# A change to a kernel

A Trainium2 kernel in raw Bass. Each change is traced through the code before it is run; then its result is given, and at the end why.

## The inputs

The reference program's inputs, by name, type and shape:

~~~text
L0_attn_x: float32 [4, 1024, 256]
L0_attn_miu_x: float32 [1, 1, 256]
L0_attn_lam: float32 [5, 1, 1, 256]
L0_attn_A: float32 [256, 160]
L0_attn_Bp: float32 [5, 32, 256]
L0_attn_td_miu: float32 [1, 1, 256]
L0_attn_tdA: float32 [256, 64]
L0_attn_tdB: float32 [64, 256]
L0_attn_u: float32 [4, 64]
L0_attn_Wk: float32 [256, 256]
L0_attn_Wv: float32 [256, 256]
L0_attn_Wr: float32 [256, 256]
L0_attn_Wo: float32 [256, 256]
L0_attn_Wg1: float32 [256, 160]
L0_attn_Wg2: float32 [160, 256]
L0_attn_gamma: float32 [256]
L0_attn_beta: float32 [256]
L0_ffn_Wr: float32 [256, 8]
L0_ffn_br: float32 [8]
L0_ffn_W1: float32 [8, 256, 512]
L0_ffn_b1: float32 [8, 512]
L0_ffn_W2: float32 [8, 512, 256]
L0_ffn_b2: float32 [8, 256]
~~~

## The kernel

This version passes the check below. Parts that the changes do not touch are left out, as marked.

~~~python
from contextlib import ExitStack
import numpy as np
import concourse.bass as bass
from concourse import mybir
F32 = mybir.dt.float32
F32R = mybir.dt.float32r
I32 = mybir.dt.int32
U32 = mybir.dt.uint32
ALU = mybir.AluOpType
ACT = mybir.ActivationFunctionType
AX = mybir.AxisListType
P = 128
NB, T, C = 4, 1024, 256
TOK = NB * T
CC = C // P
HEAD = 64
H2 = P // HEAD
NT = TOK // P
NCH = T // P
HID, E = 512, 8
HC = HID // P
LORA, NS = 32, 5
GR = NS * LORA
TDR = 64
GROUPS = CC * H2
EPS_LN = 1e-5
EPS_GN = 1e-5 * GROUPS
LEAF = 32
LEVELS = [0, 1, 2, 4, 8, 16]
UB = NB // 2
UN = UB * P
NU = 2 * NCH
FT = (TOK + E * (P - 1)) // P
FPT = FT // (NCH - 1)
MX, TDM, UU, LAM = [CC * n for n in range(4)]
NVEC = LAM + CC * NS
IDN, TRI, ONE = 0, P, 2 * P
NCONST = 3 * P
RANK8 = 0
TILE_AT = RANK8 + E * NT
TILE_NO = TILE_AT + E * NT
IOTA = TILE_NO + FT * (E - 1)
ROW = IOTA + P
SPARE = ROW + NT
NROUTE = SPARE + FT
CODES = NS * TOK
COLS = CC * UN
CHUNK_TOT = sum(COLS // B for B in (1, 2, 4, 8, 16, 32, 64))
NLEV = len(LEVELS)
NPAIR = NLEV + 2
LSTEP = 512 // (CC * UB)
NGROW = 7
NJ = 2 * NB
TC5 = NS * P
CSN, CRN = 64, 64
def seq(u, c):
    return 2 * c + u
def nth(u, c, n):
    return 2 * n + u + 1 if c == 0 else 5 * seq(u, c) + n + 1
def program(nc, io):
    with ExitStack() as ctx:
        def sb(name, shape, dt=F32):
            return ctx.enter_context(nc.sbuf_tensor(name, shape, dt))
        xnT = sb("xnT", [P, CC, NB, T + 1])
        w1 = sb("w1", [P, E * CC * HID])
        w2 = sb("w2", [P, E * HC * C])
        b1c = sb("b1c", [P, E * HC])
        bst = sb("bst", [P, NS, C], F32R)
        tdA = sb("tdA", [P, CC, TDR])
        tdB = sb("tdB", [TDR, C])
        wk, wr, wv, wo = (sb(n, [P, CC, C]) for n in ("wk", "wr", "wv", "wo"))
        wg1 = sb("wg1", [P, CC, GR])
        wg2 = sb("wg2", [P, 2, C])
        vec = sb("vec", [P, NVEC])
        gab = sb("gab", [P, 2, C])
        con = sb("con", [P, NCONST])
        msk = sb("msk", [P, len(LEVELS), LEAF], U32)
        brr = sb("brr", [P, E])
        S = sb("S", [P, 2, UB * CC, P])
        slot = sb("slot", [P, NT], I32)
        place = sb("place", [P, 2, NT], I32)
        placef = sb("placef", [P, 2, NT])
        src_row = sb("src_row", [P, FT], I32)
        dst_row = sb("dst_row", [P, FT], I32)
        spare = sb("spare", [P, FT])
        prob = sb("prob", [P, NT])
        expert = sb("expert", [1, FT], I32)
        small = sb("small", [P, 96])
        cd = sb("cd", [P, 2, NS, UN])
        mix = sb("mix", [P, 3, CC, UB, P])
        ba = sb("ba", [P, CC, UB, P])
        R = sb("R", [P, 2, CC, UB, P])
        K = sb("K", [P, 2, CC, UB, P])
        D = sb("D", [P, 2, 2 * CC * UN])
        V = sb("V", [P, 2, UB, C])
        tg = sb("tg", [P, 2, 2, UN])
        tw = sb("tw", [TDR, UN])
        AT = sb("AT", [P, 2, H2, CC, UB, P])
        AP_ = sb("AP_", [P, H2, CC, UB, LEAF])
        Ku = sb("Ku", [P, CC, UB, P])
        sq = sb("sq", [P, UB, C])
        yn = sb("yn", [P, UB, C])
        z = sb("z", [P, UB, C])
        Kt, zT = yn, sq
        res = sb("res", [P, 2, UB, C])
        xs = sb("xs", [P, 2, C])
        xsT = sb("xsT", [P, CC, P])
        hs = sb("hs", [P, HID])
        hsT = sb("hsT", [P, HC, P])
        ys = sb("ys", [P, 2, C])
        b2t = sb("b2t", [P, 2, C])
        gn2 = sb("gn2", [P, 2, UB * GROUPS])
        gv, gy = (gn2[:, n, :] for n in range(2))
        PS = [ctx.enter_context(nc.psum_tensor(f"PS{n}", [P, 512], F32)) for n in range(4)]
        YB = ctx.enter_context(nc.psum_tensor("YB", [P, 1024], F32))
        G = PS[0:2]
        FA, FB = PS[2], PS[3]
        LL = ctx.enter_context(nc.psum_tensor("LL", [P, 1024], F32))
        L = [LL[:, 0:512], LL[:, 512:1024]]
        pairs = LL[:, :].rearrange("p (g n) -> p g n", n=LSTEP)
        Y, BB = YB[:, 0:512], YB[:, 512:1024]
        xn_d = nc.dram_tensor("xn_d", [1 + TOK, C], F32, kind="Internal").ap()
        ys_d = nc.dram_tensor("ys_d", [1 + TOK + FT * P, C], F32, kind="Internal").ap()
        cdh_d = nc.dram_tensor("cdh_d", [LORA, CODES], F32, kind="Internal").ap()
        cdl_d = nc.dram_tensor("cdl_d", [LORA, CODES], F32, kind="Internal").ap()
        at_d = nc.dram_tensor("at_d", [TOK, C], F32, kind="Internal").ap()
        s = {n: ctx.enter_context(nc.semaphore("s_" + n)) for n in (
            "c1 c2 w x0 x1 x2 x3 x4 x5 x6 x7 xk ch0 ch1 cl0 cl1 z_pool omx bn ag ve rs nm xna xnd tr tc sc lg xx hm h hi lo "
            "ls bst wvc ew1 ew2 "
            "step exp cnt slot ohp inv srow drow ex "
            "cr0 cr1 "
            "ba mm m x tA tw tB d km k vm v rm r gm tg "
            "ku lev a gr big spread "
            "kT kt y sq S_dec sm S_new gg va gv gy yg ym yb z zt zc om res0 res1 o st0 st1 "
            "xs0 xs1 b20 b21 fxt fx fhm fhc fht fh fym fy ys0 ys1 "
            "fg0 fg1 fg2 fg3 fa0 fa1 fa2 fa3 fs fl out").split()}
        def cvec(col, cc):
            return vec[:, col + cc:col + cc + 1]
        def flat(a):
            return a.rearrange("p b n -> p (b n)")
        def flat4(a):
            return a.rearrange("p c b n -> p (c b n)")
        def heads(a):
            return a.rearrange("p (g i) -> p g i", i=HEAD)
        def bcast(a, n):
            return a.rearrange("p (g o) -> p g o", o=1).broadcast_to([a.shape[0], a.shape[1], n])
        ident = con[:, IDN:IDN + P]
        aT = AT[:, 0].rearrange("p h c b n -> p (h c b n)")
# ... lines 149 to 174 left out
        def xrow(j, shift):
            return xnT[:, :, j // 2, 512 * (j % 2) + shift:512 * (j % 2) + shift + 512]
        def moments_of(j):
            h = j % 2
            return (small[:, 64 * h:64 * h + 24].rearrange("p (t k) -> p t k", t=4),
                    small[:, 24 + 12 * h:32 + 12 * h].rearrange("p (t k) -> p t k", t=4),
                    small[:, 32 + 12 * h:36 + 12 * h], small[:, 88 + 4 * h:92 + 4 * h])
        def pair_of(j):
            return G if j % 2 == 0 else [FA, FB]
        def kept(d, j, t):
            return d[:, TC5 * (4 * j + t):TC5 * (4 * j + t + 1)]
        def xunit(u, c, shift):
            return xnT[:, :, UB * u:UB * (u + 1), c * P + shift:c * P + shift + P]
        def mixture(u, c, n):
            if (u, c) == (1, 0):
                return (yn, z, sq)[n % 3][:, :, :].rearrange("p b n -> p (b n)").rearrange("p (c b n) -> p c b n", c=CC, b=UB)
            return mix[:, n % 3, :, :, :]
        def mixed_in(u, c, n, cc):
            return mixture(u, c, n)[:, cc, :, :].rearrange("p b n -> p (b n)")
        def steps(u, c):
            if (u, c) == (1, 0):
                return xs[:, :, :].rearrange("p t c -> p (t c)").rearrange("p (c b n) -> p c b n", c=CC, b=UB)
            return ba[:, :, :, :]
        def totals(u, B):
            at = 0 if B == 1 else sum(COLS // b for b in (1, 2, 4, 8, 16, 32, 64) if b < B)
            return D[:, u, at:at + COLS // B]
        USE = {n: i for i, n in enumerate(("m0", "m1", "tw", "m2", "d", "k", "m3", "v", "m4", "r", "tg"))}
        def bank(u, c, name):
            return [FA, FB][USE[name] % 2] if (u, c) == (1, 0) else G[(USE[name] + u) % 2]
        def setup_done(eng):
            eng.wait_ge(s["sc"], NJ)
            eng.wait_ge(s["hm"], NJ)
            eng.wait_ge(s["h"], NJ)
            eng.wait_ge(s["hi"], NJ)
            eng.wait_ge(s["lo"], NJ)
            eng.wait_ge(s["ls"], 1)
        def tensor_program(pe):
            def ln_transpose(j):
                pe.wait_ge(s["xna"], j + 1)
                pe.wait_ge(s["xnd"], j + 1)
                if j == 0:
                    pe.wait_ge(s["c1"], 80)
                elif j > 1:
                    pe.wait_ge(s["sc"], j - 1)
                for cc in range(CC):
                    for t in range(4):
                        i1 = pe.transpose(pair_of(j)[cc][:, P * t:P * (t + 1)], xtok[:, 4 * j + t, cc * P:(cc + 1) * P], ident)
                i1.then_inc(s["tr"])
            def ln_logits(j):
                pe.wait_ge(s["tc"], j + 1)
                for t in range(4):
                    n = 4 * j + t
                    for cc in range(CC):
                        i1 = pe.matmul(L[0][:, n * E:(n + 1) * E], xrow(j, 1)[:, cc, t * P:(t + 1) * P], wrt[:, cc, :], start=(cc == 0), stop=(cc == 1))
                i1.then_inc(s["lg"])
            def ln_codes(j):
                pe.wait_ge(s["xx"], j + 1)
                if j:
                    pe.wait_ge(s["h"], j)
                for g in range(NS):
                    for cc in range(CC):
                        for t in range(4):
                            i1 = pe.matmul(YB[LORA * t:LORA * (t + 1), g * P:(g + 1) * P], wA[:, cc, LORA * g:LORA * (g + 1)],
                                           xxb[j % 2][:, cc, t * P:(t + 1) * P], start=(cc == 0), stop=(cc == 1), tile_position=(0, LORA * t))
                i1.then_inc(s["hm"])
            def counts():
                oh = flat(res[:, 0, :, :])[:, 256:512]
                pe.wait_ge(s["step"], 8)
                pe.matmul(FA[:, 0:NT * E], con[:, TRI:TRI + P], oh, start=True, stop=True)
                pe.matmul(FB[:, 0:NT * E], con[:, ONE:ONE + P], oh, start=True, stop=True).then_inc(s["cnt"])
            def rows_of_tiles(g):
                pe.wait_ge(s["slot"], 6)
                pe.wait_ge(s["ohp"], g + 1)
                for t in range(8 * g, 8 * g + 8):
                    i1 = pe.matmul(Y[:, 0:FT], at_row[:, t, :], at_tile[:, t, :], start=(t == 0), stop=(t == NT - 1))
                if g == 3:
                    i1.then_inc(s["inv"])
            def mixed(u, c, n):
                q = seq(u, c)
                if n == 0:
                    pe.wait_ge(s[f"cr{u}"], CRN * (c + 1))
                    if q > 1:
                        pe.wait_ge(s["r"], q)
                    elif q:
                        pe.wait_ge(s["step"], 9)
                elif n == 1:
                    if q > 1:
                        pe.wait_ge(s["tg"], q)
                elif n == 2:
                    pe.wait_ge(s["m"], nth(u, c, 1))
                elif n == 3:
                    pe.wait_ge(s["d"], q + 1)
                else:
                    pe.wait_ge(s["m"], nth(u, c, 3))
                bk = bank(u, c, f"m{n}")
                for cc in range(CC):
                    i1 = pe.matmul(bk[:, cc * UN:(cc + 1) * UN], bst[:, n, cc * P:(cc + 1) * P], cd[:, u, n, :].bitcast(F32R), start=True, stop=True)
                i1.then_inc(s["mm"])
            def decay_down(u, c):
                q = seq(u, c)
                pe.wait_ge(s["x"], nth(u, c, 0))
                pe.wait_ge(s["m"], nth(u, c, 0))
                bk = bank(u, c, "tw")
                for cc in range(CC):
                    i1 = pe.matmul(bk[0:TDR, 0:UN], tdA[:, cc, :], mixed_in(u, c, 0, cc), start=(cc == 0), stop=(cc == 1))
                i1.then_inc(s["tA"])
            def decay_up(u, c):
                q = seq(u, c)
                pe.wait_ge(s["tw"], q + 1)
                bk = bank(u, c, "d")
                for cc in range(CC):
                    i1 = pe.matmul(bk[:, cc * UN:(cc + 1) * UN], tdB[:, cc * P:(cc + 1) * P], tw[:, :], start=True, stop=True)
                i1.then_inc(s["tB"])
            def project(u, c, name, w, n):
                for co in range(CC):
                    for cc in range(CC):
                        i1 = pe.matmul(bank(u, c, name)[:, co * UN:(co + 1) * UN], w[:, cc, co * P:(co + 1) * P], mixed_in(u, c, n, cc), start=(cc == 0), stop=(cc == 1))
                return i1
            def key(u, c):
                q = seq(u, c)
                pe.wait_ge(s["x"], nth(u, c, 1))
                pe.wait_ge(s["m"], nth(u, c, 2))
                project(u, c, "k", wk, 1).then_inc(s["km"])
            def value(u, c):
                q = seq(u, c)
                pe.wait_ge(s["x"], nth(u, c, 2))
                pe.wait_ge(s["k"], q + 1)
                bk = bank(u, c, "v")
                for b in range(UB):
                    for cc in range(CC):
                        i1 = pe.matmul(bk[:, b * C:(b + 1) * C], mixture(u, c, 2)[:, cc, b, :], wv[:, cc, :], start=(cc == 0), stop=(cc == 1))
                i1.then_inc(s["vm"])
            def receptance(u, c):
                q = seq(u, c)
                pe.wait_ge(s["x"], nth(u, c, 3))
                pe.wait_ge(s["v"], q + 1)
                project(u, c, "r", wr, 3).then_inc(s["rm"])
            def gate_down(u, c):
                q = seq(u, c)
                pe.wait_ge(s["x"], nth(u, c, 4))
                pe.wait_ge(s["m"], nth(u, c, 4))
                bk = bank(u, c, "tg")
                for k, (m0, m1) in enumerate(((0, P), (P, GR))):
                    for cc in range(CC):
                        i1 = pe.matmul(bk[0:m1 - m0, k * UN:(k + 1) * UN], wg1[:, cc, m0:m1], mixed_in(u, c, 4, cc), start=(cc == 0), stop=(cc == 1))
                i1.then_inc(s["gm"])
            def level(u, c, li):
# ... lines 322 to 332 left out
                for cc in range(CC):
                    for b in range(UB):
                        for k in range(P // LEAF):
                            at = slice(LEAF * k, LEAF * (k + 1))
                            for h in range(H2):
                                rows = slice(HEAD * h, HEAD * (h + 1))
                                now = R[rows, u, cc, b, at]
                                if li:
                                    B = LEVELS[li]
# ... lines 342 to 361 left out
            def key_back(u, c):
                q = seq(u, c)
                pe.wait_ge(s["gr"], NGROW * (q + 1))
                if q:
                    pe.wait_ge(s["o"], q)
                for b in range(UB):
                    for cc in range(CC):
                        i1 = pe.transpose(BB[:, b * C + cc * P:b * C + (cc + 1) * P], K[:, u, cc, b, :], ident)
                i1.then_inc(s["kT"])
# ... lines 371 to 389 left out
            def state(u, c):
                pe.wait_ge(s["kt"], seq(u, c) + 1)
                for b in range(UB):
                    for cc in range(CC):
                        for h in range(H2):
                            g = b * CC + cc
                            i1 = pe.matmul(BB[HEAD * h:HEAD * (h + 1), g * HEAD:(g + 1) * HEAD],
                                           Kt[:, b, cc * P + HEAD * h:cc * P + HEAD * (h + 1)], V[:, u, b, cc * P + h * HEAD:cc * P + (h + 1) * HEAD],
                                           start=True, stop=True, tile_position=(0, HEAD * h))
                i1.then_inc(s["sm"])
            def gate_up(u, c):
                q = seq(u, c)
                pe.wait_ge(s["tg"], q + 1)
                pe.wait_ge(s["S_new"], q + 1)
                for b in range(UB):
                    pe.matmul(BB[:, b * C:(b + 1) * C], tg[:, u, 0, b * P:(b + 1) * P], wg2[:, 0, :], start=True, stop=False)
                    i1 = pe.matmul(BB[:, b * C:(b + 1) * C], tg[0:GR - P, u, 1, b * P:(b + 1) * P], wg2[0:GR - P, 1, :], start=False, stop=True)
                i1.then_inc(s["gg"])
            def gated_back(u, c):
                pe.wait_ge(s["z"], seq(u, c) + 1)
                for b in range(UB):
                    for cc in range(CC):
                        i1 = pe.transpose(Y[:, b * C + cc * P:b * C + (cc + 1) * P], z[:, b, cc * P:(cc + 1) * P], ident)
                i1.then_inc(s["zt"])
            def output(u, c):
                pe.wait_ge(s["zc"], seq(u, c) + 1)
                for b in range(UB):
                    for cc in range(CC):
                        i1 = pe.matmul(BB[:, b * C:(b + 1) * C], zT[:, b, cc * P:(cc + 1) * P], wo[:, cc, :], start=(cc == 0), stop=(cc == 1))
                i1.then_inc(s["om"])
            number = {}
            def tokens(f):
                pe.wait_ge(s[f"xs{f % 2}"], 16 * (f // 2 + 1))
                if f == 0:
                    pe.wait_ge(s["ex"], 1)
                    pe.wait_ge(s["r"], 2)
                    pe.wait_ge(s["tg"], 2)
                else:
                    pe.wait_ge(s["fh"], f)
                for cc in range(CC):
                    i1 = pe.transpose(FA[:, cc * P:(cc + 1) * P], xs[:, f % 2, cc * P:(cc + 1) * P], ident)
                i1.then_inc(s["fxt"])
                number[f] = pe.value_load(expert[0:1, f:f + 1], min_val=0, max_val=E - 1)
            def hidden(f):
                pe.wait_ge(s["fx"], f + 1)
                if f:
                    pe.wait_ge(s["fy"], f)
                else:
                    pe.wait_ge(s["ew1"], 144)
                for cc in range(CC):
                    i1 = pe.matmul(FB[:, :], xsT[:, cc, :], w1[:, bass.ds(number[f] * (CC * HID) + cc * HID, HID)], start=(cc == 0), stop=(cc == 1))
                i1.then_inc(s["fhm"])
            def hidden_back(f):
                pe.wait_ge(s["fhc"], f + 1)
                for k in range(HC):
                    i1 = pe.transpose(FA[:, k * P:(k + 1) * P], hs[:, k * P:(k + 1) * P], ident)
                i1.then_inc(s["fht"])
            def down(f):
                pe.wait_ge(s["fh"], f + 1)
                if f == 0:
                    pe.wait_ge(s["ew2"], 128)
                for k in range(HC):
                    i1 = pe.matmul(FB[:, 0:C], hsT[:, k, :], w2[:, bass.ds(number[f] * (HC * C) + k * C, C)], start=(k == 0), stop=(k == HC - 1))
                i1.then_inc(s["fym"])
            for j in range(NJ + 1):
                if j < NJ:
                    ln_transpose(j)
                if j:
                    ln_logits(j - 1)
                    ln_codes(j - 1)
            counts()
            setup_done(pe)
            pe.wait_ge(s["bst"], 1)
            pe.wait_ge(s["w"], 192)
            mixed(0, 0, 0)
            mixed(1, 0, 0)
            mixed(0, 0, 1)
            mixed(1, 0, 1)
            decay_down(0, 0)
            decay_down(1, 0)
            mixed(0, 0, 2)
            decay_up(0, 0)
            rows_of_tiles(0)
            mixed(1, 0, 2)
            decay_up(1, 0)
            key(0, 0)
            rows_of_tiles(1)
            mixed(0, 0, 3)
            key(1, 0)
            rows_of_tiles(2)
            mixed(1, 0, 3)
            pe.wait_ge(s["wvc"], 1)
            value(0, 0)
            rows_of_tiles(3)
            mixed(0, 0, 4)
            receptance(0, 0)
            pe.wait_ge(s["z_pool"], 4)
            level(0, 0, 0)
# ... lines 488 to 612 left out
        def vector_program(dve):
# ... lines 614 to 627 left out
            def normalise(j):
                st, mv, rs, nm = moments_of(j)
                dve.wait_ge(s["rs"], j + 1)
                dve.scalar_tensor_tensor(nm, mv[:, :, 0], -1.0, rs, ALU.mult, ALU.mult).then_inc(s["nm"])
                for t in (2, 3):
                    i1 = dve.tensor_scalar(xtok[:, 4 * j + t, :], xall[:, 4 * j + t, :], mv[:, t, 0:1], rs[:, t:t + 1], ALU.subtract, ALU.mult)
                i1.then_inc(s["xnd"])
            def shifted(j):
                dve.wait_ge(s["tc"], j + 1)
                dve.wait_ge(s["sc"], j + 1)
                for cc in range(CC):
                    i1 = dve.scalar_tensor_tensor(xxb[j % 2][:, cc, :], xrow(j, 0)[:, cc, :], cvec(MX, cc), xxb[j % 2][:, cc, :], ALU.mult, ALU.add)
                i1.then_inc(s["xx"])
            def low_codes(j):
                dve.wait_ge(s["hi"], j + 1)
                if j > 1:
                    dve.wait_ge(s[f"cl{j % 2}"], CSN * (j // 2))
                dve.tensor_tensor(codes_l[j % 2].bitcast(F32R), codes_f[j % 2], codes_h[j % 2], ALU.subtract).then_inc(s["lo"])
            def logits():
                dve.wait_ge(s["lg"], NJ)
                dve.tensor_tensor(Lg, L[0][:, 0:NT * E].rearrange("p (t e) -> p t e", e=E),
                                  brr[:, :].rearrange("p (o e) -> p o e", o=1).broadcast_to([P, NT, E]), ALU.add).then_inc(s["ls"])
            def weights():
                dve.wait_ge(s["c2"], 80)
                dve.tensor_copy(bst[:, :, :], braw).then_inc(s["step"])
                dve.wait_ge(s["step"], 1)
                at = slice(2 * LORA, 4 * LORA)
                dve.tensor_tensor(bst[at, :, :], braw[at, :, :], bst[at, :, :].bitcast(F32), ALU.subtract).then_inc(s["bst"])
            def centred():
                mwv = small[:, 48:56]
                wv3 = wv[:, :, :].rearrange("p c (h i) -> p (c h) i", i=HEAD)
                dve.wait_ge(s["w"], 192)
                dve.tensor_reduce(mwv, wv3, AX.X, ALU.add).then_inc(s["step"])
                dve.wait_ge(s["step"], 2)
                dve.tensor_scalar(mwv, mwv, 1.0 / HEAD, None, ALU.mult).then_inc(s["step"])
                dve.wait_ge(s["step"], 3)
                dve.tensor_tensor(wv3, wv3, bcast(mwv, HEAD), ALU.subtract).then_inc(s["wvc"])
            def area(n):
                return flat(res[:, n // 2, :, :])[:, 256 * (n % 2):256 * (n % 2) + 256].rearrange("p (t e) -> p t e", e=E)
            ex, oh, pre, tot = (area(n) for n in range(4))
            Lg = lgs.rearrange("p (t e) -> p t e", e=E)
            m1 = small[:, 0:NT]
            tl, en = small[:, 32:40], small[:, 40:48]
            rank8 = rout[:, RANK8:RANK8 + NT * E].rearrange("p (t e) -> p t e", e=E)
            def step(n, i1):
                i1.then_inc(s["step"])
                dve.wait_ge(s["step"], n)
# ... lines 675 to 694 left out
            def totals_of_tiles():
                dve.wait_ge(s["cnt"], 1)
                dve.tensor_copy(pre, FA[:, 0:NT * E].rearrange("p (t e) -> p t e", e=E))
                step(9, dve.tensor_copy(tot, FB[:, 0:NT * E].rearrange("p (t e) -> p t e", e=E)))
                for e in range(E):
                    i1 = dve.tensor_tensor_scan(ex[:, :, e], tot[:, :, e], tot[:, :, e], 0.0, ALU.add, ALU.bypass)
                step(10, i1)
            def tiles_of_experts():
                cnt = ex[:, NT - 1, :]
                cmp = lgs.rearrange("p (e j) -> p e j", e=E)
                tile_at = rout[:, TILE_AT:TILE_AT + E * NT].rearrange("p (e j) -> p e j", e=E)
                step(11, dve.tensor_tensor(cmp, bcast(cnt, NT), tile_at, ALU.is_gt))
                step(12, dve.tensor_reduce(tl, cmp, AX.X, ALU.add))
                step(13, dve.tensor_tensor_scan(en, tl, tl, 0.0, ALU.add, ALU.bypass))
                step(14, dve.tensor_tensor(tl, en, tl, ALU.subtract))
                step(15, dve.tensor_scalar(tl, tl, float(P), None, ALU.mult))
            def places():
                step(16, dve.tensor_tensor(pre, pre, ex, ALU.add))
                step(17, dve.tensor_tensor(pre, pre, tot, ALU.subtract))
                step(18, dve.tensor_tensor(pre, pre, tl.rearrange("p (o e) -> p o e", o=1).broadcast_to([P, NT, E]), ALU.add))
            def slots():
                step(19, dve.tensor_tensor(pre, pre, oh, ALU.mult))
                step(20, dve.tensor_reduce(m1, pre, AX.X, ALU.add))
                dve.tensor_copy(slot[:, :], m1).then_inc(s["slot"])
# ... lines 719 to 730 left out
            def at_rows(g):
                iota = rout[:, IOTA:IOTA + P].rearrange("p (o n) -> p o n", o=1).broadcast_to([P, 8, P])
                dve.tensor_tensor(at_row[:, 8 * g:8 * g + 8, :], iota, bcast(placef[:, 1, 8 * g:8 * g + 8], P), ALU.is_equal).then_inc(s["ohp"])
            def rows_of_tiles():
                dve.wait_ge(s["inv"], 1)
                dve.tensor_copy(src_row[:, :], Y[:, 0:FT]).then_inc(s["srow"])
                dve.scalar_tensor_tensor(spare[:, :], Y[:, 0:FT], 0.0, rout[:, SPARE:SPARE + FT], ALU.is_equal, ALU.mult).then_inc(s["drow"])
                dve.wait_ge(s["drow"], 1)
                dve.tensor_tensor(dst_row[:, :], spare[:, :], Y[:, 0:FT], ALU.add).then_inc(s["drow"])
            def experts_of_tiles():
                tno = rout[0:1, TILE_NO:TILE_NO + FT * (E - 1)].rearrange("p (j e) -> p j e", e=E - 1)
                w2c = flat(res[0:1, 1, :, :])[:, 0:FT * (E - 1)].rearrange("p (j e) -> p j e", e=E - 1)
                ef = small[0:1, 0:FT]
                dve.wait_ge(s["slot"], 1)
                step(21, dve.tensor_tensor(w2c, tno, en[0:1, 0:E - 1].rearrange("p (o e) -> p o e", o=1).broadcast_to([1, FT, E - 1]), ALU.is_ge))
                step(22, dve.tensor_reduce(ef, w2c, AX.X, ALU.add))
                dve.tensor_copy(expert[:, :], ef).then_inc(s["ex"])
            def difference(u, c):
                q = seq(u, c)
                dve.tensor_tensor(steps(u, c), xunit(u, c, 0), xunit(u, c, 1), ALU.subtract).then_inc(s["ba"])
            def mixed(u, c, n):
                q = seq(u, c)
                dve.wait_ge(s["mm"], nth(u, c, n))
                dve.wait_ge(s["ba"], q + 1)
                if n == 0:
                    if q > 1:
                        dve.wait_ge(s["rm"], q)
                elif n == 1:
                    if q > 1:
                        dve.wait_ge(s["gm"], q)
                elif n == 2:
                    if q > 1:
                        dve.wait_ge(s["vm"], q)
                elif n == 3:
                    dve.wait_ge(s["tA"], q + 1)
                else:
                    dve.wait_ge(s["km"], q + 1)
                bk = bank(u, c, f"m{n}")
                for cc in range(CC):
                    i1 = dve.scalar_tensor_tensor(
                        mixed_in(u, c, n, cc), bk[:, cc * UN:(cc + 1) * UN], cvec(LAM + CC * n, cc),
                        steps(u, c)[:, cc, :, :].rearrange("p b n -> p (b n)"), ALU.add, ALU.mult)
                i1.then_inc(s["m"])
            def added(u, c, n):
                dve.wait_ge(s["m"], nth(u, c, n))
                buf = mixture(u, c, n)
                dve.tensor_tensor(buf, buf, xunit(u, c, 1), ALU.add).then_inc(s["x"])
            def key(u, c):
                q = seq(u, c)
                dve.wait_ge(s["km"], q + 1)
                dve.wait_ge(s["d"], q + 1)
                if q > 1:
                    dve.wait_ge(s["kT"], q - 1)
                dve.scalar_tensor_tensor(flat4(K[:, u]), D[:, u, 0:COLS], 1.0, bank(u, c, "k")[:, :], ALU.min, ALU.mult).then_inc(s["k"])
            def level(u, c, li):
                q = seq(u, c)
# ... lines 787 to 795 left out
                else:
                    B = LEVELS[li]
# ... lines 798 to 801 left out
            def grow(u, c, B, i):
# ... lines 803 to 807 left out
                if B >= 32:
                    dve.wait_ge(s["lev"], NPAIR * q + NLEV + (1 if B == 32 else 2))
                if B == 64 and q > 1:
                    dve.wait_ge(s["S_dec"], q - 1)
# ... lines 812 to 818 left out
            def levels(u, c, *of):
                for li in of:
                    level(u, c, li)
                    if li:
                        grow(u, c, LEVELS[li], li - 1)
            def decay_state(u, c):
                q = seq(u, c)
                dve.wait_ge(s["y"], q + 1)
                dve.wait_ge(s["gr"], NGROW * (q + 1))
                tot_ = D[:, u, CHUNK_TOT:CHUNK_TOT + CC * UB]
                for h in range(H2):
                    rows = slice(HEAD * h, HEAD * (h + 1))
                    Sh = S[rows, u, :, HEAD * h:HEAD * (h + 1)].rearrange("p (b c) i -> p c b i", b=UB)
                    for cc in range(CC):
                        i1 = dve.tensor_tensor(Sh[:, cc], Sh[:, cc], bcast(tot_[rows, cc * UB:(cc + 1) * UB], HEAD), ALU.mult)
                i1.then_inc(s["S_dec"])
            def add_state(u, c):
                q = seq(u, c)
                dve.wait_ge(s["sm"], q + 1)
                dve.wait_ge(s["S_dec"], q + 1)
                for h in range(H2):
                    rows = slice(HEAD * h, HEAD * (h + 1))
                    Sh = S[rows, u, :, HEAD * h:HEAD * (h + 1)]
                    i1 = dve.tensor_tensor(Sh, Sh, heads(BB[rows, 0:UB * CC * HEAD]), ALU.add)
                i1.then_inc(s["S_new"])
            def variance(u, c):
                q = seq(u, c)
                dve.wait_ge(s["sq"], q + 1)
                dve.tensor_reduce(gv, heads(flat(sq)), AX.X, ALU.add).then_inc(s["va"])
                dve.wait_ge(s["va"], q + 1)
                dve.tensor_scalar(gv, gv, 1.0 / HEAD, EPS_GN, ALU.mult, ALU.add).then_inc(s["gv"])
            def normed(u, c):
                q = seq(u, c)
                dve.wait_ge(s["gy"], q + 1)
                dve.wait_ge(s["sm"], q + 1)
                dve.tensor_tensor(heads(flat(yn)), heads(Y[:, :]), bcast(gy, HEAD), ALU.mult).then_inc(s["yg"])
            def affine(u, c):
                q = seq(u, c)
                dve.wait_ge(s["yg"], q + 1)
                dve.tensor_tensor(yn[:, :, :], yn[:, :, :], gab[:, 0:1, :].broadcast_to([P, UB, C]), ALU.mult).then_inc(s["ym"])
                dve.wait_ge(s["ym"], q + 1)
                dve.tensor_tensor(yn[:, :, :], yn[:, :, :], gab[:, 1:2, :].broadcast_to([P, UB, C]), ALU.add).then_inc(s["yb"])
            def gated(u, c):
                q = seq(u, c)
                dve.wait_ge(s["gg"], q + 1)
                dve.wait_ge(s["yb"], q + 1)
                dve.tensor_tensor(flat(z), flat(yn), BB[:, :], ALU.mult).then_inc(s["z"])
            def out(u, c):
                dve.wait_ge(s["om"], seq(u, c) + 1)
                dve.wait_ge(s[f"res{u}"], 16 * (c + 1))
                r2 = flat(res[:, u, :, :])
                dve.tensor_tensor(r2, r2, BB[:, :], ALU.add).then_inc(s["o"])
            def expert_out(f):
                dve.wait_ge(s["fym"], f + 1)
                dve.wait_ge(s[f"b2{f % 2}"], 16 * (f // 2 + 1))
                if f > 1:
                    dve.wait_ge(s[f"ys{f % 2}"], 16 * (f // 2))
                dve.tensor_tensor(ys[:, f % 2, :], FB[:, 0:C], b2t[:, f % 2, :], ALU.add).then_inc(s["fy"])
            def sums(b, ks):
                dve.wait_ge(s[f"fa{b}"], 16)
                dve.wait_ge(s[f"fg{b}"], 16)
                for k in ks:
                    n = b * NCH + k
                    i1 = dve.scalar_tensor_tensor(fa[:, b, k, :], fg[:, b, k, :], prob[:, n:n + 1], fa[:, b, k, :], ALU.mult, ALU.add)
                return i1
# ... lines 884 to 1044 left out
        def scalar_program(act):
            def normalise(j):
                st, mv, rs, nm = moments_of(j)
                act.wait_ge(s["nm"], j + 1)
                for t in range(2):
                    i1 = act.activation(xtok[:, 4 * j + t, :], xall[:, 4 * j + t, :], ACT.Identity, bias=nm[:, t:t + 1], scale=rs[:, t:t + 1])
                i1.then_inc(s["xna"])
            def columns(j):
                act.wait_ge(s["tr"], j + 1)
                for cc in range(CC):
                    i1 = act.activation(xrow(j, 1)[:, cc, :], pair_of(j)[cc][:, :], ACT.Copy)
                i1.then_inc(s["tc"])
                if j > 1:
                    act.wait_ge(s["hm"], j - 1)
                for cc in range(CC):
                    i1 = act.activation(xxb[j % 2][:, cc, :], pair_of(j)[cc][:, :], ACT.Copy, scale=omx[:, cc:cc + 1])
                i1.then_inc(s["sc"])
            def codes(j):
                act.wait_ge(s["hm"], j + 1)
                if j > 1:
                    act.wait_ge(s["lo"], j - 1)
                act.activation(codes_f[j % 2].rearrange("p (t g) -> p t g", g=NS), YB[:, 0:TC5].rearrange("p (g t) -> p t g", g=NS), ACT.Tanh).then_inc(s["h"])
                act.wait_ge(s["h"], j + 1)
                if j > 1:
                    act.wait_ge(s[f"ch{j % 2}"], CSN * (j // 2))
                act.activation(codes_h[j % 2].bitcast(F32R), codes_f[j % 2], ACT.Copy).then_inc(s["hi"])
            def exponentials():
                ex = flat(res[:, 0, :, :])[:, 0:256]
                act.wait_ge(s["step"], 5)
                act.activation(ex, ex, ACT.Exp).then_inc(s["exp"])
            def decay_down(u, c):
                q = seq(u, c)
                act.wait_ge(s["tA"], q + 1)
                if q:
                    act.wait_ge(s["tB"], q)
                act.activation(tw[:, :], bank(u, c, "tw")[0:TDR, 0:UN], ACT.Tanh).then_inc(s["tw"])
            def decay(u, c):
                q = seq(u, c)
                act.wait_ge(s["tB"], q + 1)
                if q > 1:
                    act.wait_ge(s["gr"], NGROW * (q - 2) + 1)
                for cc in range(CC):
                    i1 = act.activation(D[:, u, cc * UN:(cc + 1) * UN], bank(u, c, "d")[:, cc * UN:(cc + 1) * UN], ACT.Exp, bias=cvec(TDM, cc))
                i1.then_inc(s["d"])
            def value(u, c):
                q = seq(u, c)
                act.wait_ge(s["vm"], q + 1)
                if q > 1:
                    act.wait_ge(s["sm"], q - 1)
                act.activation(flat(V[:, u, :, :]), bank(u, c, "v")[:, :], ACT.Copy).then_inc(s["v"])
            def receptance(u, c):
                q = seq(u, c)
                act.wait_ge(s["rm"], q + 1)
                if q > 1:
                    act.wait_ge(s["y"], q - 1)
                act.activation(flat4(R[:, u]), bank(u, c, "r")[:, :], ACT.Copy).then_inc(s["r"])
            def gate_down(u, c):
                q = seq(u, c)
                act.wait_ge(s["gm"], q + 1)
                if q > 1:
                    act.wait_ge(s["gg"], q - 1)
                for k, rows in enumerate((P, GR - P)):
                    i1 = act.activation(tg[0:rows, u, k, :], bank(u, c, "tg")[0:rows, k * UN:(k + 1) * UN], ACT.Tanh)
                i1.then_inc(s["tg"])
            def bonus(u, c):
                q = seq(u, c)
                act.wait_ge(s["k"], q + 1)
                if q:
                    act.wait_ge(s["lev"], NPAIR * (q - 1) + 1)
                for cc in range(CC):
                    i1 = act.activation(Ku[:, cc, :, :].rearrange("p b n -> p (b n)"), K[:, u, cc, :, :].rearrange("p b n -> p (b n)"),
                                        ACT.Copy, scale=cvec(UU, cc))
                i1.then_inc(s["ku"])
            def block(u, c, B):
                q = seq(u, c)
                act.wait_ge(s["lev"], NPAIR * q + NLEV + (1 if B == 32 else 2))
                if q > 1:
                    act.wait_ge(s["y"], q - 1)
                for s0 in range(0, P, 2 * B):
                    i1 = act.activation(AT[s0:s0 + B, u, :, :, :, s0 + B:s0 + 2 * B].rearrange("p h c b n -> p (h c b) n"),
                                        pairs[s0:s0 + B, :, 0:B], ACT.Copy)
                i1.then_inc(s["big"])
            def spread(u, c):
                act.wait_ge(s["a"], NLEV * (seq(u, c) + 1))
                for k in range(P // LEAF):
                    at = slice(LEAF * k, LEAF * (k + 1))
                    i1 = act.activation(AT[at, u, :, :, :, at].rearrange("p h c b n -> p (h c b) n"),
                                        AP_[at, :, :, :, :].rearrange("p h c b n -> p (h c b) n"), ACT.Copy)
                i1.then_inc(s["spread"])
            def key_back(u, c):
                q = seq(u, c)
                act.wait_ge(s["kT"], q + 1)
                if q:
                    act.wait_ge(s["z"], q)
                else:
                    act.wait_ge(s["gm"], 2)
                act.activation(flat(Kt), BB[:, :], ACT.Copy).then_inc(s["kt"])
            def squares(u, c):
                q = seq(u, c)
                act.wait_ge(s["y"], q + 1)
                if q:
                    act.wait_ge(s["om"], q)
                act.activation(flat(sq), Y[:, :], ACT.Square).then_inc(s["sq"])
            def gated_back(u, c):
                act.wait_ge(s["zt"], seq(u, c) + 1)
                act.activation(flat(zT), Y[:, :], ACT.Copy).then_inc(s["zc"])
            number = {}
            def tokens(f):
                act.wait_ge(s["fxt"], f + 1)
                if f:
                    act.wait_ge(s["fhm"], f)
                act.activation(xsT[:, :, :].rearrange("p c n -> p (c n)"), FA[:, 0:C], ACT.Copy).then_inc(s["fx"])
                number[f] = act.value_load(expert[0:1, f:f + 1], min_val=0, max_val=E - 1)
            def hidden(f):
                act.wait_ge(s["fhm"], f + 1)
                if f:
                    act.wait_ge(s["fht"], f)
                act.activation(hs[:, :], FB[:, :], ACT.Copy).then_inc(s["fhc"])
            def rectified(f):
                act.wait_ge(s["fht"], f + 1)
                if f:
                    act.wait_ge(s["fym"], f)
                for k in range(HC):
                    i1 = act.activation(hsT[:, k, :], FA[:, k * P:(k + 1) * P], ACT.Relu, bias=b1c[:, bass.ds(number[f] * HC + k, 1)])
                i1.then_inc(s["fh"])
            for dst, src in ((con[:, :], io["con"]), (vec[:, :], io["vec"]), (brr[:, :], io["br"].partition_broadcast(P)),
                             (wrt, io["Wr"].rearrange("(c p) n -> p c n", p=P)),
                             (wA, io["A"].rearrange("(c p) n -> p c n", p=P))):
                act.dma_start(dst, src).then_inc(s["c1"], 16)
            for q in range(4):
                act.dma_start(braw[LORA * q:LORA * (q + 1), :, :], io["Bp"].rearrange("s r c -> r s c")).then_inc(s["c2"], 16)
            act.dma_start(rout, io["rout"]).then_inc(s["c2"], 16)
            act.wait_ge(s["c1"], 80)
            act.wait_ge(s["omx"], 1)
            for j in range(NJ + 2):
                if j < NJ:
                    normalise(j)
                if j > 1:
                    codes(j - 2)
                if j < NJ:
                    columns(j)
            j = NJ - 1
            act.wait_ge(s["hi"], NJ)
            for t in range(4):
                act.dma_start(kept(cdh_d, j, t), codes_h[j % 2][LORA * t:LORA * (t + 1), :]).then_inc(s[f"ch{j % 2}"], 16)
            setup_done(act)
            exponentials()
            act.wait_ge(s["w"], 192)
            decay_down(0, 0)
            decay_down(1, 0)
            decay(0, 0)
            decay(1, 0)
            bonus(0, 0)
            act.wait_ge(s["bst"], 1)
            value(0, 0)
            receptance(0, 0)
            value(1, 0)
            receptance(1, 0)
            gate_down(0, 0)
            gate_down(1, 0)
# ... lines 1205 to 1275 left out
        def gpsimd_program(pool):
            def inverse_deviation(j):
                rs = moments_of(j)[2]
                pool.wait_ge(s["ve"], j + 1)
                pool.tensor_tensor(rs, rs, mhalf[:, 0:1].broadcast_to([P, 4]), ALU.pow).then_inc(s["rs"])
            def difference(u, c):
                pool.wait_ge(s["m"], nth(u, c, 0) - 1)
                pool.tensor_tensor(ba[:, :, :, :], xunit(u, c, 0), xunit(u, c, 1), ALU.subtract).then_inc(s["ba"])
            def deviation(u, c):
                pool.wait_ge(s["gv"], seq(u, c) + 1)
                pool.tensor_tensor(gy, gv, mhalf[:, 0:1].broadcast_to([P, UB * GROUPS]), ALU.pow).then_inc(s["gy"])
            def tokens(f):
                if f == 0:
                    pool.wait_ge(s["srow"], 1)
                    pool.wait_ge(s["xk"], 16 * (NJ + 1))
                if f > 1:
                    pool.wait_ge(s["fxt"], f - 1)
                else:
                    pool.wait_ge(s["m"], nth(1, 0, 4))
                pool.indirect_dma_start(xs[:, f % 2, :], None, xn_d, bass.IndirectOffsetOnAxis(src_row[:, f:f + 1], 0)).then_inc(s[f"xs{f % 2}"], 16)
            def expert_rows(f):
                if f == 0:
                    pool.wait_ge(s["drow"], 2)
                pool.wait_ge(s["fy"], f + 1)
                pool.indirect_dma_start(ys_d, bass.IndirectOffsetOnAxis(dst_row[:, f:f + 1], 0), ys[:, f % 2, :], None).then_inc(s[f"ys{f % 2}"], 16)
            def affine(u, c):
                q = seq(u, c)
                pool.wait_ge(s["yg"], q + 1)
                pool.tensor_tensor(yn[:, :, :], yn[:, :, :], gab[:, 0:1, :].broadcast_to([P, UB, C]), ALU.mult).then_inc(s["ym"])
                pool.wait_ge(s["ym"], q + 1)
                pool.tensor_tensor(yn[:, :, :], yn[:, :, :], gab[:, 1:2, :].broadcast_to([P, UB, C]), ALU.add).then_inc(s["yb"])
# ... lines 1307 to 1350 left out
        def sync_program(sp):
            def load(j):
                sp.dma_start(xall[:, 4 * j:4 * j + 4, :], xdr[j, :, :, :]).then_inc(s[f"x{j}"], 16)
            def keep_codes(j):
                if j < NJ - 1:
                    sp.wait_ge(s["hi"], j + 1)
                    for t in range(4):
                        sp.dma_start(kept(cdh_d, j, t), codes_h[j % 2][LORA * t:LORA * (t + 1), :]).then_inc(s[f"ch{j % 2}"], 16)
                sp.wait_ge(s["lo"], j + 1)
                for t in range(4):
                    sp.dma_start(kept(cdl_d, j, t), codes_l[j % 2][LORA * t:LORA * (t + 1), :]).then_inc(s[f"cl{j % 2}"], 16)
            def codes(u, c):
                q = seq(u, c)
                if c:
                    sp.wait_ge(s["mm"], nth(u, c - 1, 4))
                for k in range(4):
                    src = (cdl_d if k % 2 else cdh_d).rearrange("r (s b t) -> r s b t", s=NS, b=NB)
                    sp.dma_start(cd[LORA * k:LORA * (k + 1), u, :, :].rearrange("r s (b n) -> r s b n", b=UB),
                                 src[:, :, UB * u:UB * (u + 1), c * P:(c + 1) * P]).then_inc(s[f"cr{u}"], 16)
            def rows(u, c):
                if c:
                    sp.wait_ge(s[f"st{u}"], 16 * c)
                sp.dma_start(res[:, u, :, :], xres[c, u, :, :, :]).then_inc(s[f"res{u}"], 16)
            def store(u, c):
                sp.wait_ge(s["o"], seq(u, c) + 1)
                sp.dma_start(aout[c, u, :, :, :], res[:, u, :, :]).then_inc(s[f"st{u}"], 16)
            def bias(f):
                if f > 1:
                    sp.wait_ge(s["fy"], f - 1)
                e = sp.value_load(expert[0:1, f:f + 1], min_val=0, max_val=E - 1)
                sp.dma_start(b2t[:, f % 2, :], io["b2"][bass.ds(e * C, C)].partition_broadcast(P)).then_inc(s[f"b2{f % 2}"], 16)
            sp.wait_ge(s["z_pool"], 2)
            for j in range(NJ):
                load(j)
            for dst, src in (
                    (tdA[:, :, :], io["tdA"].rearrange("(c p) n -> p c n", p=P)), (tdB[:, :], io["tdB"]),
                    (wk[:, :, :], io["WkT"].rearrange("(c p) n -> p c n", p=P)),
                    (wv[:, :, :], io["WvT"].rearrange("(c p) n -> p c n", p=P)),
                    (wr[:, :, :], io["WrT"].rearrange("(c p) n -> p c n", p=P)),
                    (wg1[:, :, :], io["Wg1"].rearrange("(c p) n -> p c n", p=P)),
                    (wo[:, :, :], io["WoT"].rearrange("(c p) n -> p c n", p=P)),
                    (wg2[:, 0, :], io["Wg2"][0:P, :]), (wg2[0:GR - P, 1, :], io["Wg2"][P:GR, :]),
                    (gab[:, 0, :], io["gamma"].partition_broadcast(P)), (gab[:, 1, :], io["beta"].partition_broadcast(P)),
                    (msk[:, :, :], io["msk"])):
                sp.dma_start(dst, src).then_inc(s["w"], 16)
            sp.dma_start(xn_d[0:1, :], hsT[0:1, 0:CC, :]).then_inc(s["xk"], 16)
            for j in range(NJ):
                sp.wait_ge(s["xna"], j + 1)
# ... lines 1399 to 1405 left out
            codes(1, 0)
            sp.dma_start(b1c[:, :], io["b1c"]).then_inc(s["ew1"], 16)
            sp.wait_ge(s["xk"], 16 * (NJ + 1))
            sp.wait_ge(s["tr"], NJ)
            for e in range(E):
                sp.dma_start(w2[:, e * HC * C:(e + 1) * HC * C].rearrange("p (c n) -> p c n", c=HC),
                             io["W2"][e].rearrange("(c p) n -> p c n", p=P)).then_inc(s["ew2"], 16)
            sp.wait_ge(s["inv"], 1)
            for e in range(E):
                sp.dma_start(w1[:, e * CC * HID:(e + 1) * CC * HID].rearrange("p (c n) -> p c n", c=CC),
                             io["W1"][e].rearrange("(c p) n -> p c n", p=P)).then_inc(s["ew1"], 16)
            codes(0, 1)
            sp.wait_ge(s["ex"], 1)
# ... lines 1419 to 1461 left out
def constants():
# ... lines 1463 to 1468 left out
    rout[:, RANK8:RANK8 + NT * E] = np.tile(E - np.arange(E), NT)
    rout[:, TILE_AT:TILE_AT + E * NT] = np.tile(P * np.arange(NT), E)
# ... lines 1471 to 1477 left out
        at = (s == t) if B == 0 else (s // (2 * B) == t // (2 * B)) & (s % (2 * B) < B) & (t % (2 * B) >= B)
        msk[:, n, 0:LEAF if B == 0 else LEAF // 2] = at if B == 0 else at.reshape(P, -1, 2, B)[:, :, 1].reshape(P, LEAF // 2)
    return con, rout, msk
def kernel(**inp):
# ... lines 1482 to 1497 left out
    io = {k: nc.dram_tensor(f"in_{k}", v.shape, mybir.dt.from_np(v.dtype), kind="ExternalInput").ap()
          for k, v in arrays.items()}
    io["out"] = nc.dram_tensor("out", (TOK, C), F32, kind="ExternalOutput").ap()
# ... lines 1501 to 1504 left out
~~~

## The check

Each version is built for the chip and then run in the instruction-level simulator with its race detector on. The run must end, and the outputs must be finite and agree with the reference within bounds. A version can fail by a data race, a semaphore race, a deadlock, NaN or inf, wrong values, a read of memory that it has not written, or a refusal by the build. The simulator fills memory that was never written with NaN and refuses most reads of bytes that still belong to an earlier tile. The race detector takes semaphore waits and drains, with what follows from them, as order. Queue order serves between TensorE's matmuls and transposes, except in the row-tile case below; on another engine it does not order a compute instruction's write after an earlier compute instruction's read, whatever the distance. It also counts as data races, when nothing orders them, two engines on one PSUM bank and 32-partition quadrant, reads included; two matmuls from different row tiles of one tiling mode into one bank and quadrant; and two Pool instructions in which different Q7 cores both read or both write the same 16 partitions, the cores being counted from each operand's start partition. A wait on an engine's compute instruction covers its earlier compute instructions. Most reads of SBUF or PSUM bytes last written under another tensor's name are refused, padding included.

## Change 1, to the kernel above

~~~diff
--- before.py
+++ after.py
@@ -67,7 +67,7 @@
         b1c = sb("b1c", [P, E * HC])
         bst = sb("bst", [P, NS, C], F32R)
         tdA = sb("tdA", [P, CC, TDR])
-        tdB = sb("tdB", [TDR, C])
+        tdB = sb("tdB", [UB * TDR, C])
         wk, wr, wv, wo = (sb(n, [P, CC, C]) for n in ("wk", "wr", "wv", "wo"))
         wg1 = sb("wg1", [P, CC, GR])
         wg2 = sb("wg2", [P, 2, C])
@@ -94,7 +94,7 @@
         D = sb("D", [P, 2, 2 * CC * UN])
         V = sb("V", [P, 2, UB, C])
         tg = sb("tg", [P, 2, 2, UN])
-        tw = sb("tw", [TDR, UN])
+        tw = sb("tw", [UB * TDR, P])
         AT = sb("AT", [P, 2, H2, CC, UB, P])
         AP_ = sb("AP_", [P, H2, CC, UB, LEAF])
         Ku = sb("Ku", [P, CC, UB, P])
@@ -276,14 +276,19 @@
                 pe.wait_ge(s["m"], nth(u, c, 0))
                 bk = bank(u, c, "tw")
                 for cc in range(CC):
-                    i1 = pe.matmul(bk[0:TDR, 0:UN], tdA[:, cc, :], mixed_in(u, c, 0, cc), start=(cc == 0), stop=(cc == 1))
+                    for b in range(UB):
+                        i1 = pe.matmul(bk[TDR * b:TDR * (b + 1), 0:P], tdA[:, cc, :], mixed_in(u, c, 0, cc)[:, b * P:(b + 1) * P],
+                                       start=(cc == 0), stop=(cc == 1), tile_position=(0, TDR * b))
                 i1.then_inc(s["tA"])
             def decay_up(u, c):
                 q = seq(u, c)
                 pe.wait_ge(s["tw"], q + 1)
                 bk = bank(u, c, "d")
                 for cc in range(CC):
-                    i1 = pe.matmul(bk[:, cc * UN:(cc + 1) * UN], tdB[:, cc * P:(cc + 1) * P], tw[:, :], start=True, stop=True)
+                    for b in range(UB):
+                        rows = slice(TDR * b, TDR * (b + 1))
+                        i1 = pe.matmul(bk[:, cc * UN + b * P:cc * UN + (b + 1) * P], tdB[rows, cc * P:(cc + 1) * P], tw[rows, :],
+                                       start=True, stop=True, tile_position=(TDR * b, 0))
                 i1.then_inc(s["tB"])
             def project(u, c, name, w, n):
                 for co in range(CC):
@@ -460,7 +465,7 @@
             counts()
             setup_done(pe)
             pe.wait_ge(s["bst"], 1)
-            pe.wait_ge(s["w"], 192)
+            pe.wait_ge(s["w"], 208)
             mixed(0, 0, 0)
             mixed(1, 0, 0)
             mixed(0, 0, 1)
@@ -656,7 +661,7 @@
             def centred():
                 mwv = small[:, 48:56]
                 wv3 = wv[:, :, :].rearrange("p c (h i) -> p (c h) i", i=HEAD)
-                dve.wait_ge(s["w"], 192)
+                dve.wait_ge(s["w"], 208)
                 dve.tensor_reduce(mwv, wv3, AX.X, ALU.add).then_inc(s["step"])
                 dve.wait_ge(s["step"], 2)
                 dve.tensor_scalar(mwv, mwv, 1.0 / HEAD, None, ALU.mult).then_inc(s["step"])
@@ -1077,7 +1082,7 @@
                 act.wait_ge(s["tA"], q + 1)
                 if q:
                     act.wait_ge(s["tB"], q)
-                act.activation(tw[:, :], bank(u, c, "tw")[0:TDR, 0:UN], ACT.Tanh).then_inc(s["tw"])
+                act.activation(tw[:, :], bank(u, c, "tw")[:, 0:P], ACT.Tanh).then_inc(s["tw"])
             def decay(u, c):
                 q = seq(u, c)
                 act.wait_ge(s["tB"], q + 1)
@@ -1189,7 +1194,7 @@
                 act.dma_start(kept(cdh_d, j, t), codes_h[j % 2][LORA * t:LORA * (t + 1), :]).then_inc(s[f"ch{j % 2}"], 16)
             setup_done(act)
             exponentials()
-            act.wait_ge(s["w"], 192)
+            act.wait_ge(s["w"], 208)
             decay_down(0, 0)
             decay_down(1, 0)
             decay(0, 0)
@@ -1383,7 +1388,7 @@
             for j in range(NJ):
                 load(j)
             for dst, src in (
-                    (tdA[:, :, :], io["tdA"].rearrange("(c p) n -> p c n", p=P)), (tdB[:, :], io["tdB"]),
+                    (tdA[:, :, :], io["tdA"].rearrange("(c p) n -> p c n", p=P)), *((tdB[TDR * b:TDR * (b + 1), :], io["tdB"]) for b in range(UB)),
                     (wk[:, :, :], io["WkT"].rearrange("(c p) n -> p c n", p=P)),
                     (wv[:, :, :], io["WvT"].rearrange("(c p) n -> p c n", p=P)),
                     (wr[:, :, :], io["WrT"].rearrange("(c p) n -> p c n", p=P)),
~~~

### Trace

1. Hunks in order.
- `tdB` grows from `[TDR, C]` = [64, 256] to `[UB * TDR, C]` = [128, 256].
- `tw` changes from [64, 256] to [128, 128].
- `decay_down` on TensorE issues one matmul per (cc, b), into partitions `TDR*b:TDR*(b+1)`, columns 0:128 of bank "tw", at `tile_position=(0, TDR * b)`.
- `decay_up` issues one matmul per (cc, b), reading rows `64b:64b+64` of `tdB` and `tw`, writing all partitions of bank "d", at `tile_position=(TDR * b, 0)`.
- Three waits on `w` (TensorE, VectorE `centred`, ScalarE) go from 192 to 208.
- ScalarE's Tanh reads `bank(u, c, "tw")[:, 0:P]` into the whole of `tw`.
- The sync loads turn one `tdB` DMA into two, one per 64-partition half.

2. Space. The free dimension of `tdB` stays 256 fp32 = 1024 B. That of `tw` drops from 1024 B to 512 B. The Trainium skill gives an SBUF of 128 partitions, and 128 rows fit. No growth per partition, so this closes.

3. The `w` count. Loads in the printed tuple before: tdA, tdB, wk, wv, wr, wg1, wo, two for wg2, two for gab, msk, which is 12, and 12 * 16 = 192. After: `*((tdB[TDR * b:TDR * (b + 1), :], io["tdB"]) for b in range(UB))` yields b = 0 and b = 1, so 13, and 13 * 16 = 208. The three printed waits ask for exactly the full total, so no partial count can satisfy them and no wait asks for more than arrives. Whether a left-out line waits on `w` at another value cannot be seen. Each DMA writes [64, 256] from the source `io["tdB"]`, and together they cover rows 0-127 of `tdB`, so both halves are written before use.

4. `decay_down(0, 0)`. `USE["tw"]` is 2 and u = 0, so the bank is G[0]. Trips:
- cc = 0, b = 0: out G[0][0:64, 0:128], `start=True`, position (0, 0).
- cc = 0, b = 1: out G[0][64:128, 0:128], `start=True`, position (0, 64).
- cc = 1, b = 0 and b = 1: the same outputs, `start=False`, `stop=True`.

Does the second `start=True` clear the first group's written bits? A start clears the bank on the quadrants it writes; b = 0 covers quadrants 0 and 1, b = 1 covers 2 and 3. The two groups are disjoint, so both cc = 1 matmuls accumulate properly. Are these different row tiles? Both contract over 128 partitions, from row 0; only the column position differs. The PSUM page of the Trainium skill says different column tiles may use one bank on disjoint partitions. The output start partition 64 agrees with column position 64. No conflict here.

The moving operand is `mixed_in(u, c, 0, cc)[:, b*P:(b+1)*P]`, [128, 128] of the flattened (b n), so b selects its batch. The contents are right.

5. Tanh. `act.wait_ge(s["tA"], q + 1)` covers all four matmuls, since the increment is on the last. The read of G[0][:, 0:128] touches 128 partitions, all written. The output [128, 128] holds batch b in rows 64b onward. Overwriting `tw` is guarded by `if q: act.wait_ge(s["tB"], q)`, which waits for the previous `decay_up` to finish reading. For `decay_down(1, 0)` the bank is FA, with the same shapes. Nothing wrong arises.

6. `decay_up(0, 0)`. `USE["d"]` is 4, so the bank is G[(4 + 0) % 2] = G[0], one [128, 512] fp32 tensor, exactly one 2 KiB bank. Trips:
- cc = 0, b = 0: columns 0:128, operands rows 0:64, position (0, 0).
- cc = 0, b = 1: columns 128:256, operands rows 64:128, position (64, 0).
- cc = 1, b = 0: columns 256:384, position (0, 0).
- cc = 1, b = 1: columns 384:512, position (64, 0).

Values: `lhsT` is [64, 128] and `rhs` is [64, 128], both starting at partition 64b, as the row position requires. Column `cc * UN + b * P` keeps the layout that `decay` reads as `[:, cc*UN:(cc+1)*UN]`. Each group is a single matmul with `start=True`, and clearing bits does not clear data, so the numbers intended are right.

7. Is there an order between the b = 0 and b = 1 matmuls? Between them stands no `wait_ge`; only the last carries `then_inc(s["tB"])`. Both write all 128 partitions, hence all four quadrants of bank G[0]. Row position 0 and row position 64, with 64 contraction rows each, are two different row tiles of the same tiling mode. The check states that queue order serves between TensorE instructions except across row tiles, and counts two matmuls from different row tiles of one mode into one bank and quadrant as a data race. The PSUM page of the Trainium skill agrees: different row tiles cannot access one bank at the same time, software must synchronise them, and such writes raise a collision or give wrong sums. Do disjoint columns rescue it? No; the rule is by bank and quadrant, not by address. The suspicion stands.

8. Does the kernel already put row tiles in one bank elsewhere? `level` slices `R[rows, ...]` with `rows = slice(HEAD * h, HEAD * (h + 1))`, also 64-row tiles. Its output lines are left out. `pairs` spans the two banks of `LL` in eight groups of 128, which leaves room for one bank per h, but the unseen lines are not needed for step 7.

9. Remaining instances. `decay_up(1, 0)` has bank index 4 % 2 = 0, FA, the same pattern. Later chunks return to G[(4 + u) % 2]. Every call repeats the unordered pair, so no schedule avoids it.

10. Does something fail before? In `tensor_program` the order is `mixed`, `decay_down(0, 0)`, `decay_down(1, 0)`, `mixed(0, 0, 2)`, `decay_up(0, 0)`. The changed pieces ahead of it closed in steps 3 to 5. The operands are legal: bases 0 and 64, fp32, output to PSUM. A refusal by the build has no printed support.

11. Weighing: the loads, waits, layout and values hold up. The certain fault is the pair in `decay_up`, positions (0, 0) and (64, 0), all quadrants of one bank with nothing between them. It should be reported at the first call. The forecast is a data race by PSUM bank conflict.

Verdict before the run: it fails with a data race (chance of passing: 4 in 100).

### Result

The version failed with a data race.

~~~text
PsumBankConflict: PSUM bank conflict (core 0): PE WRITE(PS0) and the earlier PE WRITE(PS0) both use PSUM bank 0, partitions 0-31, and nothing orders them: the earlier instruction is PE instruction #469 and engine PE is only synchronized with PE instructions through #462. PSUM collision: two Tensor Engine matmuls from different row tiles (stationary operands at SBUF partitions 0 and 64, tiling mode 64x128) write the same PSUM bank quadrant (partitions 0-127 and 0-127) without ordering. The PE array runs different row tiles of one tiling mode concurrently; on trn2 this is NRT error 1004 (PSUM_COLLISION) at 4 or more fp32 columns per matmul and silently wrong sums at 1-2 columns.
Prior Instruction I-581 :  PE Matmult wait:S[s_tw]>=1 out=[dt.float32@PS0_set:[[512, 128], [1, 128]]] in=[dt.float32@tw_set:[[128, 64], [1, 128]], dt.float32@tdB_set:[[256, 64], [1, 128]]] start_tensor_calc=True stop_tensor_calc=True tile_size=(64, 128) tile_position=(0, 0) 
Current Instruction I-582 :  PE Matmult out=[dt.float32@PS0_set+128:[[512, 128], [1, 128]]] in=[dt.float32@tw_set+8192:[[128, 64], [1, 128]], dt.float32@tdB_set+16384:[[256, 64], [1, 128]]] start_tensor_calc=True stop_tensor_calc=True tile_size=(64, 128) tile_position=(64, 0) 
Prior Instruction Traceback:
  File
~~~

## Trying a fix

Step 7 found it: I-581 at tile_position (0, 0) and I-582 at (64, 0), both in PS0, are the cc = 0 pair of `decay_up(0, 0)`. Prior #469 lies beyond #462, the last synchronized one. A completion wait must stand between the row tiles.

~~~diff
--- before.py
+++ after.py
@@ -130,5 +130,5 @@
             "step exp cnt slot ohp inv srow drow ex "
             "cr0 cr1 "
-            "ba mm m x tA tw tB d km k vm v rm r gm tg "
+            "ba mm m x tA tw tR tB d km k vm v rm r gm tg "
             "ku lev a gr big spread "
             "kT kt y sq S_dec sm S_new gg va gv gy yg ym yb z zt zc om res0 res1 o st0 st1 "
@@ -285,7 +285,10 @@
                 pe.wait_ge(s["tw"], q + 1)
                 bk = bank(u, c, "d")
-                for cc in range(CC):
-                    for b in range(UB):
-                        rows = slice(TDR * b, TDR * (b + 1))
+                for b in range(UB):
+                    rows = slice(TDR * b, TDR * (b + 1))
+                    if b:
+                        i1.then_inc(s["tR"])
+                        pe.wait_ge(s["tR"], q + 1)
+                    for cc in range(CC):
                         i1 = pe.matmul(bk[:, cc * UN + b * P:cc * UN + (b + 1) * P], tdB[rows, cc * P:(cc + 1) * P], tw[rows, :],
                                        start=True, stop=True, tile_position=(TDR * b, 0))
~~~

Both (0, 0) matmuls now come first, and the wait on `tR` covers them before either (64, 0) matmul. With UB = 2 each call adds one increment, so `q + 1` fits if the left-out calls follow `seq` order, which is likely. Columns, values and the final `tB` stay as they were. The remaining risks are a left-out line that waits on `w` at 192 or a clash with a left-out row tile; both look small. Chance of passing: 88 in 100.

The patched version passed the check.

The passing run bears out the forecast; the patched version was not run on a chip. The patch cures the fault: the wait on `tR` orders the row tiles at every call of `decay_up`. It gives up their overlap, which separate banks could keep, though at `decay_up(0, 0)` the other bank of `G` holds `m2` until `m` reaches `nth(0, 0, 2)`. The column tiles of `decay_down` stay. That left-out calls follow `seq` order was a guess.

## Why change 1 failed

The check's text decides the case: queue order does not serve across row tiles of one tiling mode, and two of them in one bank and quadrant, with nothing to order them, race even on disjoint columns. Before the change both matmuls of `decay_up` read `tdB` and `tw` on partitions 0-63, one row tile, where queue order was enough.

A chip would be harmed: the message names error 1004 at four or more fp32 columns per matmul, and each matmul here writes 128.

The trace in hindsight. The verdict before the run was right, and step 7 decided it: two row positions, one bank, all quadrants, no wait. Step 4 holds too, since the column tiles of `decay_down` raised nothing, neither before the message nor in the patched version. Recounted: 13 loads give 208, and `LSTEP` is 128, giving eight groups in `pairs`. Step 8's room for one bank per `h` rests on left-out lines, and nothing depends on it.

To carry over. When matmuls take their operands from different row tiles of one tiling mode, check that no two of them write the same PSUM bank and quadrant unless the later one waits for the completion of the earlier, since disjoint columns do not separate them.
